# Full two-layer GNN kernel in hand-synchronised Bass: adjacency streamed in column blocks for layer one, skewed normalisation and projection stages, then a second adjacency pass

A Trainium2 kernel in raw Bass, reviewed for correctness before it was run.

## The reference

~~~python
import numpy as np
import jax
import jax.numpy as jnp
def _softmax(x, axis=-1):
    return jax.nn.softmax(x, axis=axis)
def _gelu(x):
    return jax.nn.gelu(x, approximate=True)
def _silu(x):
    return jax.nn.silu(x)
def _sigmoid(x):
    return jax.nn.sigmoid(x)
def _layernorm(x, axis=-1, eps=1e-05):
    m = jnp.mean(x, axis=axis, keepdims=True)
    v = jnp.var(x, axis=axis, keepdims=True)
    return (x - m) / jnp.sqrt(v + eps)
def _scatter_add(tgt, idx, src, axis=0):
    return tgt.at[idx].add(src)
def _segment_sum(src, seg, n):
    return jax.ops.segment_sum(src, seg, n)
kernel_name = 'mk_adj_preln_d2_adj_r2_517814'
def setup_inputs(seed: int=0):
    np.random.seed(seed)
    _w = jnp.asarray
    def _rec_inputs():
        import jax
        import jax.numpy as jnp
        _gk = jax.random.key(seed)
        x = 0.0001732 + 1 * jax.random.normal(jax.random.fold_in(_gk, 1), (5120, 64), jnp.float32)
        _a = jax.random.bernoulli(jax.random.fold_in(_gk, 2), 0.0015625, (5120, 5120))
        _af = _a.astype(jnp.float32)
        _af = _af * jax.random.uniform(jax.random.fold_in(_gk, 3), (5120, 5120), jnp.float32, 0.05, 0.02)
        adj = _af
        return (x, adj)
    x, adj = _rec_inputs()
    def _L0_gnn_setup():
        import jax, jax.numpy as jnp
        import numpy as np
        N_USERS = 2048
        N_ITEMS = 3072
        EMB = 64
        LN_EPS = 1e-05
        key = jax.random.key(seed)
        ks = jax.random.split(key, 10)
        N = N_USERS + N_ITEMS
        ego = jax.random.normal(ks[0], (N, EMB), jnp.float32)
        adj = (jax.random.uniform(ks[1], (N, N), jnp.float32) < 0.01).astype(jnp.float32) * 0.02
        xav = float(np.sqrt(6.0 / (EMB + EMB)))
        W_u = jax.random.uniform(ks[2], (EMB, EMB), jnp.float32, -xav, xav)
        W_i = jax.random.uniform(ks[3], (EMB, EMB), jnp.float32, -xav, xav)
        diag_u = jax.random.uniform(ks[4], (N_USERS,), jnp.float32, 0.99, 1.01)
        diag_i = jax.random.uniform(ks[5], (N_ITEMS,), jnp.float32, 0.99, 1.01)
        par_u = jax.random.uniform(ks[6], (2,), jnp.float32, 0.0, 0.99)
        par_i = jax.random.uniform(ks[7], (2,), jnp.float32, 0.0, 0.99)
        ln_gamma = jnp.ones((EMB,), jnp.float32)
        ln_beta = jnp.zeros((EMB,), jnp.float32)
        return {'ego_embeddings': ego, 'adj': adj, 'W_u': W_u, 'diag_u': diag_u, 'par_u': par_u, 'W_i': W_i, 'diag_i': diag_i, 'par_i': par_i, 'ln_gamma': ln_gamma, 'ln_beta': ln_beta}
    _L0_gnn_all = _L0_gnn_setup()
    _L0_gnn_in = {k: v for k, v in _L0_gnn_all.items() if k in ('W_u', 'diag_u', 'par_u', 'W_i', 'diag_i', 'par_i', 'ln_gamma', 'ln_beta')}
    del _L0_gnn_all
    def _L1_gnn_setup():
        import jax, jax.numpy as jnp
        import numpy as np
        N = 8192
        F = 64
        O = 64
        key = jax.random.key(seed)
        k1, k2, k3 = jax.random.split(key, 3)
        features = jax.random.normal(k1, (N, F), dtype=jnp.float32)
        adj = jax.random.uniform(k2, (N, N), dtype=jnp.float32)
        W = jax.random.normal(k3, (O, 2 * F), dtype=jnp.float32)
        return {'features': features, 'adj': adj, 'W': W}
    _L1_gnn_all = _L1_gnn_setup()
    _L1_gnn_in = {k: v for k, v in _L1_gnn_all.items() if k in ('W',)}
    del _L1_gnn_all
    return {'x': x, 'adj': adj, 'L0_gnn_W_u': _L0_gnn_in['W_u'], 'L0_gnn_diag_u': _L0_gnn_in['diag_u'], 'L0_gnn_par_u': _L0_gnn_in['par_u'], 'L0_gnn_W_i': _L0_gnn_in['W_i'], 'L0_gnn_diag_i': _L0_gnn_in['diag_i'], 'L0_gnn_par_i': _L0_gnn_in['par_i'], 'L0_gnn_ln_gamma': _L0_gnn_in['ln_gamma'], 'L0_gnn_ln_beta': _L0_gnn_in['ln_beta'], 'L1_gnn_W': _L1_gnn_in['W']}
def reference(x, adj, L0_gnn_W_u, L0_gnn_diag_u, L0_gnn_par_u, L0_gnn_W_i, L0_gnn_diag_i, L0_gnn_par_i, L0_gnn_ln_gamma, L0_gnn_ln_beta, L1_gnn_W):
    import jax
    import jax.numpy as jnp
    def _L0_gnn_ref(ego_embeddings, adj, W_u, diag_u, par_u, W_i, diag_i, par_i, ln_gamma, ln_beta):
        import jax, jax.numpy as jnp
        import numpy as np
        N_USERS = 2048
        N_ITEMS = 3072
        EMB = 64
        LN_EPS = 1e-05
        nu = diag_u.shape[0]
        res = ego_embeddings
        ego_u = ego_embeddings[:nu]
        ego_i = ego_embeddings[nu:]
        u = par_u[0] * par_u[1] * (diag_u[:, None] * ego_u @ W_u) + ego_u
        i = par_i[0] * par_i[1] * (diag_i[:, None] * ego_i @ W_i) + ego_i
        e = jnp.concatenate([u, i], axis=0)
        h = adj @ (adj.T @ e)
        mu = jnp.mean(h, axis=-1, keepdims=True)
        var = jnp.var(h, axis=-1, keepdims=True)
        out = (h - mu) * jax.lax.rsqrt(var + LN_EPS) * ln_gamma + ln_beta + res
        return out
    def _L1_gnn_ref(features, adj, W):
        import jax, jax.numpy as jnp
        import numpy as np
        N = 8192
        F = 64
        O = 64
        deg = jnp.sum(adj, axis=1, keepdims=True)
        neigh = adj @ features / (deg + 1.0)
        data = jnp.concatenate([features, neigh], axis=-1)
        return data @ W.T
    h = jnp.maximum(_layernorm(x, axis=-1), 0.0)
    x = x + _L0_gnn_ref(h, adj, L0_gnn_W_u, L0_gnn_diag_u, L0_gnn_par_u, L0_gnn_W_i, L0_gnn_diag_i, L0_gnn_par_i, L0_gnn_ln_gamma, L0_gnn_ln_beta)
    h = jnp.maximum(_layernorm(x, axis=-1), 0.0)
    x = x + _L1_gnn_ref(h, adj, L1_gnn_W)
    return x
_drawn_inputs = setup_inputs
def setup_inputs(seed=0):
    import zlib
    import numpy as np
    out = dict(_drawn_inputs(seed))
    spreads = {'L0_gnn_ln_gamma': (1.0, 0.2), 'L0_gnn_ln_beta': (0.0, 0.1)}
    factors = {}
    for name, (base, spread) in spreads.items():
        noise = np.random.default_rng([zlib.crc32(name.encode()), seed]).standard_normal(out[name].shape)
        drawn = base * np.exp(spread * noise) if base else spread * noise
        out[name] = jnp.asarray(drawn.astype(out[name].dtype))
    for name, factor in factors.items():
        out[name] = (out[name] * factor).astype(out[name].dtype)
    return out
~~~

## The kernel

A first version; none has passed the check yet.

The kernel computes both pre-normalised graph layers in one launch with explicit semaphores on all five engines. The first pass streams adj in ten 512-column blocks, accumulates adj.T @ e, transposes each tile into `kept`, and applies the transposed tiles one block later so that PE, ACT, DVE and DMA overlap. Layer one's norm, layer two's norm and the two weight products then run as a skewed pipeline over five row groups. The last column block, still held in `kept`, contributes its share between groups. The other columns are streamed once more through DVE 32x32 transposes into the final accumulation.

~~~python
from contextlib import ExitStack
import concourse.bass as bass
from concourse import mybir
F32 = mybir.dt.float32
BF16 = mybir.dt.bfloat16
ALU = mybir.AluOpType
ACT = mybir.ActivationFunctionType
AX = mybir.AxisListType
P = 128
N = 5120
D = 64
EPS = 1e-5
NT = N // P
W = 512
CB = W // P
NBLK = N // W
KR = CB
KN = NT - KR
QS = (N - W) // 4
LAST = N - W
BANK = 512
G = BANK // D
NG = NT // G
AG = 2
ASLOTS = 5
BG = 2
BSLOTS = 4
BT = 4
OG = 8
SMALL = 16
EARLY = 8
N_USERS = 2048
KU = (N_USERS - QS) // 32
ORDER = [NG - 1] + list(range(NG - 1))
assert NT % (AG * ASLOTS) == 0 and KN % BT == 0 and 4 * BT % (BG * BSLOTS) == 0 and KN * 32 == QS
def early_after(k):
    return (k - 8) // 4 if k >= 8 and k % 4 == 0 else None
def build(nc, x, adj, W_u, diag_u, par_u, W_i, diag_i, par_i, gamma, beta, W1, out):
    with ExitStack() as ctx:
        def sb(name, shape, dt=F32):
            return ctx.enter_context(nc.sbuf_tensor(name, shape, dt))
        def sem(name):
            return ctx.enter_context(nc.semaphore(name))
        kept = sb("kept", [P, NT, CB, P])
        xr = sb("xr", [P, NT, D])
        eg = sb("eg", [P, NT, D])
        anat = sb("anat", [P, ASLOTS * AG, W])
        bnat = sb("bnat", [P, BSLOTS * BG, QS])
        bT = sb("bT", [P, 2, KN, P])
        tsb = sb("tsb", [P, CB, D])
        ident = sb("ident", [P, P])
        zeros = sb("zeros", [P, BANK], BF16)
        degp = sb("degp", [P, NT, NBLK])
        deg = sb("deg", [P, NT])
        deg1 = sb("deg1", [P, NT])
        rdeg = sb("rdeg", [P, NT])
        dtab = sb("dtab", [NT, 2, P])
        coef = sb("coef", [P, 2, NT])
        par = sb("par", [P, 2, 2])
        parp = sb("parp", [P, 2])
        wui = sb("wui", [P, D])
        wst = sb("wst", [P, 4, P])
        wbd = sb("wbd", [P, 4, D])
        gam = sb("gam", [P, D])
        bet = sb("bet", [P, D])
        eps = sb("eps", [P, 1])
        fT = sb("fT", [P, G // 2, P])
        st = sb("st", [P, 2, G, 6])
        mv = sb("mv", [P, 4, G, 2])
        sd = sb("sd", [P, 4, G])
        rs = sb("rs", [P, 4, G])
        nm = sb("nm", [P, 2, G])
        h0 = bT[:, 0, 0:NT // 2, :].rearrange("p a (b d) -> p (a b) d", b=2)
        h2 = bT[:, 1, 0:G, :].rearrange("p g (s d) -> p g s d", s=2)
        hT = bT[:, 1, G:2 * G, :]
        ps = ctx.enter_context(nc.psum_tensor("ps", [P, 8 * BANK], F32))
        TBANK, TR = NG, NG + 1
        def bank(b, n=BANK):
            return ps[:, b * BANK:b * BANK + n]
        hacc = ps[:, 0:NG * BANK].rearrange("p (k d) -> p k d", d=D)
        tacc = bank(TBANK, CB * D).rearrange("p (c d) -> p c d", d=D)
        def nacc(k):
            at = (k % NG) * BANK + (k // NG) * D
            return ps[:, at:at + D] if isinstance(k, int) else ps[:, bass.ds(at, D)]
        x_landed = sem("x_landed")
        small_landed = sem("small_landed")
        a_landed = [sem(f"a_landed{s}") for s in range(ASLOTS)]
        b_landed = [sem(f"b_landed{s}") for s in range(BSLOTS)]
        out_stored = sem("out_stored")
        consts = sem("consts")
        tabs_T = sem("tabs_T")
        tabs = sem("tabs")
        vec = sem("vec")
        pool_own = sem("pool_own")
        h0_var = sem("h0_var")
        h0_sd = sem("h0_sd")
        h0_rs = sem("h0_rs")
        h0_ready = sem("h0_ready")
        h2_ready = sem("h2_ready")
        h2_T = sem("h2_T")
        hT_ready = sem("hT_ready")
        hw_done = sem("hw_done")
        e_ready = sem("e_ready")
        deg_summed = sem("deg_summed")
        t_done = sem("t_done")
        t_ready = sem("t_ready")
        a2_done = sem("a2_done")
        tile_T = sem("tile_T")
        tile_kept = sem("tile_kept")
        h_done = sem("h_done")
        h_copied = sem("h_copied")
        hn_var = sem("hn_var")
        hn_sd = sem("hn_sd")
        hn_ready = sem("hn_ready")
        x2_ready = sem("x2_ready")
        x2_var = sem("x2_var")
        x2_sd = sem("x2_sd")
        x2_rs = sem("x2_rs")
        f_ready = sem("f_ready")
        f_T = sem("f_T")
        fT_ready = sem("fT_ready")
        y_done = sem("y_done")
        y_added = sem("y_added")
        g_ready = sem("g_ready")
        unit_T = sem("unit_T")
        row_done = sem("row_done")
        row_final = sem("row_final")
        xrb_ready = sem("xrb_ready")
        block = ctx.enter_context(nc.Block())
        def a_landed_count(i, k):
            return (i * (NT // (AG * ASLOTS)) + k // (AG * ASLOTS) + 1) * 64
        @block.sync
        def _(sp):
            for q in range(4):
                sp.dma_start(xr[32 * q:32 * q + 32, 0:KN, :],
                             x[q * QS:(q + 1) * QS, :].rearrange("(k r) d -> r k d", r=32)).then_inc(x_landed, 16)
            sp.dma_start(xr[:, KN:NT, :], x[LAST:N, :].rearrange("(k p) d -> p k d", p=P)).then_inc(x_landed, 16)
            def load_a(i, k, c0):
                n = i * NT + k
                s, y = k // AG % ASLOTS, k % (AG * ASLOTS)
                if not (isinstance(i, int) and n < AG * ASLOTS):
                    freed = n - AG * ASLOTS + AG
                    sp.wait_ge(tile_T, freed)
                    sp.wait_ge(deg_summed, freed)
                for q in (0, 2, 1, 3):
                    if k < KN:
                        src = adj[q * QS + 32 * k:q * QS + 32 * (k + AG), c0].rearrange("(y r) c -> r y c", r=32)
                    else:
                        src = adj[LAST + (k - KN) * P:LAST + (k - KN + AG) * P, c0].rearrange(
                            "(y q r) c -> q r y c", q=4, r=32)[q]
                    sp.dma_start(anat[32 * q:32 * q + 32, y:y + AG, :], src).then_inc(a_landed[s], 16)
            def load_b(i, u, last=False):
                j, R = u // 4, u % 4
                s, y = u // BG % BSLOTS, u % (BG * BSLOTS)
                for q in (0, 2, 1, 3):
                    cols = slice(q * QS, (q + 1) * QS)
                    if last:
                        r0 = LAST + j * P + 32 * R
                        src = adj[r0:r0 + BG * 32, cols].rearrange("(R r) c -> r R c", r=32)
                    else:
                        src = adj[0:LAST, cols].rearrange("(R k r) c -> k r R c", R=4, r=32)[
                            bass.ds(i * BT + j, 1), :, R:R + BG, :].rearrange("k r R c -> (k r) R c")
                    sp.dma_start(bnat[32 * q:32 * q + 32, y:y + BG, :], src).then_inc(b_landed[s], 16)
            for k in range(0, NT, AG):
                load_a(0, k, slice(0, W))
            with sp.Fori(1, NBLK - 1) as i:
                for k in range(0, NT, AG):
                    load_a(i, k, bass.ds(i * W, W))
            for k in range(0, NT, AG):
                load_a(NBLK - 1, k, slice(LAST, N))
                u = early_after(k)
                if u is not None and u % BG == 0:
                    load_b(0, u)
            for u in range(EARLY, 4 * BT, BG):
                sp.wait_ge(unit_T, u - BSLOTS * BG + BG)
                load_b(0, u)
            with sp.Fori(1, KN // BT) as i:
                for u in range(0, 4 * BT, BG):
                    sp.wait_ge(unit_T, i * (4 * BT) + (u - BSLOTS * BG + BG))
                    load_b(i, u)
            for u in range(0, 4 * BT, BG):
                sp.wait_ge(unit_T, KN * 4 + u - BSLOTS * BG + BG)
                load_b(KN // BT, u, last=True)
        @block.gpsimd
        def _(pool):
            nc.gpsimd.memset(ident[:], 0.0).then_inc(pool_own, 1)
            nc.gpsimd.memset(zeros[:], 0.0).then_inc(consts, 1)
            nc.gpsimd.memset(eps[:], EPS).then_inc(consts, 1)
            pool.wait_ge(pool_own, 1)
            nc.gpsimd.affine_select(out=ident[:], in_=ident[:], compare_op=ALU.not_equal, fill=1.0, base=0,
                                    pattern=[[-1, P]], channel_multiplier=1).then_inc(consts, 1)
            own = 1
            pool.wait_ge(tabs, 2)
            pool.wait_ge(small_landed, 16 * SMALL)
            for g in range(NG):
                ks = slice(g * G, g * G + G)
                pool.wait_ge(h0_ready, g + 1)
                if g >= 1:
                    pool.wait_ge(h2_T, g)
                for s in range(2):
                    nc.gpsimd.tensor_tensor(h2[:, :, s, :], h0[:, ks, :],
                                            coef[:, s, ks].unsqueeze(2).to_broadcast([P, G, D]),
                                            ALU.mult).then_inc(h2_ready, 1)
            for g in range(NG):
                ks = slice(g * G, g * G + G)
                nc.gpsimd.tensor_tensor(xr[:, ks, :], xr[:, ks, :], h0[:, ks, :], ALU.add).then_inc(pool_own, 1)
                own += 1
                pool.wait_ge(pool_own, own)
                nc.gpsimd.tensor_tensor(xr[:, ks, :], xr[:, ks, :], bet[:].unsqueeze(1).to_broadcast([P, G, D]),
                                        ALU.add).then_inc(xrb_ready, 1)
            pool.wait_ge(xrb_ready, NG)
            for c, g in enumerate(ORDER):
                ks = slice(g * G, g * G + G)
                pool.wait_ge(hn_ready, c + 1)
                nc.gpsimd.tensor_tensor(eg[:, ks, :], eg[:, ks, :], gam[:].unsqueeze(1).to_broadcast([P, G, D]),
                                        ALU.mult).then_inc(pool_own, 1)
                own += 1
                pool.wait_ge(pool_own, own)
                nc.gpsimd.tensor_tensor(xr[:, ks, :], xr[:, ks, :], eg[:, ks, :], ALU.add).then_inc(x2_ready, 1)
        @block.tensor
        def _(pe):
            pe.wait_ge(consts, 5)
            pe.wait_ge(small_landed, 16 * SMALL)
            for s in range(2):
                nc.tensor.transpose(bank(0)[:, s * NT:(s + 1) * NT], dtab[:, s, :], ident[0:NT, 0:NT])
            for s in range(4):
                mm = nc.tensor.transpose(bank(1)[:, s * P:(s + 1) * P], wst[:, s, :], ident[:])
            mm.then_inc(tabs_T, 1)
            def e_group(g):
                pe.wait_ge(h2_ready, 2 * g + 2)
                if g == 0:
                    pe.wait_ge(tabs, 2)
                if g >= 1:
                    pe.wait_ge(hT_ready, 2 * g)
                for y in range(G):
                    mm = nc.tensor.transpose(ps[:, y * P:(y + 1) * P], h2[:, y, :, :], ident[:])
                mm.then_inc(h2_T, 1)
                pe.wait_ge(hT_ready, 2 * g + 2)
                if g >= 1:
                    pe.wait_ge(e_ready, g)
                for y in range(G):
                    mm = nc.tensor.matmul(bank(2)[:, y * D:(y + 1) * D], hT[:, y, :], wui[:], start=True, stop=True)
                mm.then_inc(hw_done, 1)
            def product_t(i, k):
                n = i * NT + k
                pe.wait_ge(a_landed[k // AG % ASLOTS], a_landed_count(i, k))
                if k == 0 and not (isinstance(i, int) and i == 0):
                    pe.wait_ge(t_ready, i)
                for c in range(CB):
                    mm = nc.tensor.matmul(tacc[:, c, :], anat[:, k % (AG * ASLOTS), c * P:(c + 1) * P], eg[:, k, :],
                                          start=(k == 0 and c == 0), stop=(k == NT - 1), skip_group_check=True)
                if k == NT - 1:
                    mm.then_inc(t_done, 1)
            def product_h(i, k):
                pe.wait_ge(tile_kept, i * NT + k + 1)
                if k == 0:
                    pe.wait_ge(t_ready, i + 1)
                for c in range(CB):
                    mm = nc.tensor.matmul(hacc[:, k, :], kept[:, k, c, :], tsb[:, c, :],
                                          start=False, stop=False, skip_group_check=True)
                return mm
            def transposes(i, k):
                n = i * NT + k
                if not (isinstance(i, int) and n < 2):
                    pe.wait_ge(tile_kept, n - 1)
                for c in range(CB):
                    mm = nc.tensor.transpose(bank(TR + k % 2)[:, c * P:(c + 1) * P],
                                             anat[:, k % (AG * ASLOTS), c * P:(c + 1) * P], ident[:])
                mm.then_inc(tile_T, 1)
            def block_steps(i):
                for k in range(NT - 2):
                    product_t(i, k)
                    product_h(i - 1, k)
                    transposes(i, k)
                product_t(i, NT - 2)
                product_t(i, NT - 1)
                product_h(i - 1, NT - 2)
                product_h(i - 1, NT - 1).then_inc(a2_done, 1)
                transposes(i, NT - 2)
                transposes(i, NT - 1)
            e_group(0)
            for k in range(NT):
                if k % G == 0:
                    pe.wait_ge(e_ready, k // G + 1)
                product_t(0, k)
                transposes(0, k)
                if k % G == 3 and k // G + 1 < NG:
                    e_group(k // G + 1)
            for b in range(NG):
                nc.tensor.matmul(bank(b), zeros[:, 0:P], zeros[:], start=True, stop=False, skip_group_check=True)
            with pe.Fori(1, NBLK - 1) as i:
                block_steps(i)
            block_steps(NBLK - 1)
            pe.wait_ge(t_ready, NBLK)
            for g in ORDER:
                for k in range(g * G, g * G + G):
                    mm = product_h(NBLK - 1, k)
                mm.then_inc(h_done, 1)
            def g_group(c):
                g = ORDER[c]
                pe.wait_ge(f_ready, c + 1)
                if c >= 1:
                    pe.wait_ge(fT_ready, c)
                for y in range(0, G, 2):
                    mm = nc.tensor.transpose(bank(TR)[:, y * D:y * D + P], eg[:, g * G + y:g * G + y + 2, :], ident[:])
                mm.then_inc(f_T, 1)
            def gw_group(c):
                pe.wait_ge(fT_ready, c + 1)
                if c >= 1:
                    pe.wait_ge(y_added, c)
                    pe.wait_ge(g_ready, c)
                for y in range(G):
                    nc.tensor.matmul(bank(TR + 1)[:, y * D:(y + 1) * D], fT[:, y // 2, :], wbd[:, y % 2, :],
                                     start=True, stop=True)
                for y in range(G):
                    mm = nc.tensor.matmul(bank(TBANK)[:, y * D:(y + 1) * D], fT[:, y // 2, :], wbd[:, 2 + y % 2, :],
                                          start=True, stop=True)
                mm.then_inc(y_done, 1)
            def kept_share(k):
                for c in range(CB):
                    nc.tensor.matmul(nacc(k), kept[:, k, c, :], eg[:, KN + c, :],
                                     start=(k < NG and c == 0), stop=False, skip_group_check=True)
            for c in range(NG):
                g_group(c)
                gw_group(c)
                if c == 0:
                    pe.wait_ge(h_copied, NG)
                    pe.wait_ge(g_ready, 1)
                if c >= 1:
                    for k in range((c - 1) * 10, c * 10):
                        kept_share(k)
            pe.wait_ge(g_ready, NG)
            with pe.Fori(0, NT // BT) as i:
                for j in range(BT):
                    k = i * BT + j
                    pe.wait_ge(unit_T, k * 4 + 4)
                    for kk in range(KN):
                        mm = nc.tensor.matmul(nacc(k), bT[:, j % 2, kk, :], eg[:, kk, :],
                                              start=False, stop=(kk == KN - 1), skip_group_check=True)
                    mm.then_inc(row_done, 1)
        @block.scalar
        def _(act):
            def small(dst, src):
                act.dma_start(dst, src).then_inc(small_landed, 16)
            act.wait_ge(consts, 4)
            small(dtab[0:KN, 0, 0:32], diag_u[0:QS].rearrange("(k r) -> k r", r=32))
            small(dtab[0:KU, 0, 32:64], diag_u[QS:N_USERS].rearrange("(k r) -> k r", r=32))
            small(dtab[KU:KN, 1, 32:64], diag_i[0:2 * QS - N_USERS].rearrange("(k r) -> k r", r=32))
            for q in (2, 3):
                small(dtab[0:KN, 1, 32 * q:32 * q + 32],
                      diag_i[q * QS - N_USERS:(q + 1) * QS - N_USERS].rearrange("(k r) -> k r", r=32))
            small(dtab[KN:NT, 1, :], diag_i[LAST - N_USERS:].rearrange("(k p) -> k p", p=P))
            small(par[:, 0, :], par_u.partition_broadcast(P))
            small(par[:, 1, :], par_i.partition_broadcast(P))
            small(wui[0:D, :], W_u)
            small(wui[D:P, :], W_i)
            for s in range(2):
                small(wst[0:D, 2 * s, 0:D], W1[:, s * D:(s + 1) * D])
                small(wst[0:D, 2 * s + 1, D:P], W1[:, s * D:(s + 1) * D])
            small(gam[:], gamma.partition_broadcast(P))
            small(bet[:], beta.partition_broadcast(P))
            def h0_std(g):
                act.wait_ge(h0_var, g + 1)
                nc.scalar.activation(sd[:, g % 2, :], mv[:, g % 2, :, 1], ACT.Sqrt, bias=eps[:]).then_inc(h0_sd, 1)
            def h0_relu(g):
                act.wait_ge(h0_rs, g + 1)
                for y in range(G):
                    a = nc.scalar.activation(h0[:, g * G + y, :], xr[:, g * G + y, :], ACT.Relu,
                                             bias=nm[:, g % 2, y:y + 1], scale=rs[:, g % 2, y:y + 1])
                a.then_inc(h0_ready, 1)
            def hT_copy(g):
                act.wait_ge(h2_T, g + 1)
                if g >= 1:
                    act.wait_ge(hw_done, g)
                for s in range(2):
                    nc.scalar.copy(hT[:, s * (G // 2):(s + 1) * (G // 2), :],
                                   bank(s).rearrange("p (y r) -> p y r", r=P)).then_inc(hT_ready, 1)
            def keep(i, k):
                act.wait_ge(tile_T, i * NT + k + 1)
                nc.scalar.copy(kept[:, k, :, :], bank(TR + k % 2).rearrange("p (c r) -> p c r", r=P)
                               ).then_inc(tile_kept, 1)
            def copy_t(i, first=False):
                act.wait_ge(t_done, i + 1)
                if not first:
                    act.wait_ge(a2_done, i)
                nc.scalar.copy(tsb[:], tacc).then_inc(t_ready, 1)
            act.wait_ge(consts, 5)
            h0_std(0)
            h0_relu(0)
            h0_std(1)
            hT_copy(0)
            h0_relu(1)
            for k in range(NT):
                keep(0, k)
                if k % G == 3:
                    g = k // G + 1
                    if g < NG:
                        hT_copy(g)
                    if g + 1 < NG:
                        h0_std(g + 1)
                        h0_relu(g + 1)
            copy_t(0, first=True)
            with act.Fori(1, NBLK - 1) as i:
                for k in range(NT - 2):
                    keep(i, k)
                copy_t(i)
                keep(i, NT - 2)
                keep(i, NT - 1)
            for k in range(NT - 2):
                keep(NBLK - 1, k)
            copy_t(NBLK - 1)
            keep(NBLK - 1, NT - 2)
            keep(NBLK - 1, NT - 1)
            for c, g in enumerate(ORDER):
                act.wait_ge(h_done, c + 1)
                nc.scalar.copy(eg[:, g * G:(g + 1) * G, :], hacc[:, g * G:(g + 1) * G, :]).then_inc(h_copied, 1)
            def std(c, which, have, give):
                act.wait_ge(have, c + 1)
                nc.scalar.activation(sd[:, which, :], mv[:, which, :, 1], ACT.Sqrt, bias=eps[:]).then_inc(give, 1)
            for s in range(NG + 4):
                if s < NG:
                    std(s, s % 2, hn_var, hn_sd)
                c = s - 2
                if 0 <= c < NG:
                    std(c, 2 + c % 2, x2_var, x2_sd)
                    act.wait_ge(x2_rs, c + 1)
                    g = ORDER[c]
                    for y in range(G):
                        a = nc.scalar.activation(eg[:, g * G + y, :], xr[:, g * G + y, :], ACT.Relu,
                                                 bias=nm[:, c % 2, y:y + 1], scale=rs[:, 2 + c % 2, y:y + 1])
                    a.then_inc(f_ready, 1)
                c = s - 2
                if 0 <= c < NG:
                    act.wait_ge(f_T, c + 1)
                    if c >= 1:
                        act.wait_ge(y_done, c)
                    nc.scalar.copy(fT[:], bank(TR).rearrange("p (y r) -> p y r", r=P)).then_inc(fT_ready, 1)
                c = s - 3
                if 0 <= c < NG:
                    g = ORDER[c]
                    act.wait_ge(y_done, c + 1)
                    nc.scalar.copy(eg[:, g * G:(g + 1) * G, :],
                                   bank(TBANK).rearrange("p (y d) -> p y d", d=D)).then_inc(g_ready, 1)
            for k in range(0, KN, OG):
                m = min(OG, KN - k)
                act.wait_ge(row_final, k + m)
                for q in range(4):
                    act.dma_start(out[q * QS + 32 * k:q * QS + 32 * (k + m), :].rearrange("(y r) d -> r y d", r=32),
                                  xr[32 * q:32 * q + 32, k:k + m, :]).then_inc(out_stored, 16)
            act.wait_ge(row_final, NT)
            act.dma_start(out[LAST:N, :].rearrange("(k p) d -> p k d", p=P), xr[:, KN:NT, :]).then_inc(out_stored, 16)
            act.wait_ge(out_stored, 16 * (4 * ((KN + OG - 1) // OG) + 1))
        @block.vector
        def _(dve):
            own = [0]
            def link(ins):
                own[0] += 1
                ins.then_inc(vec, 1)
                dve.wait_ge(vec, own[0])
            nc.vector.memset(dtab[:], 0.0).then_inc(consts, 1)
            nc.vector.memset(wst[:], 0.0).then_inc(consts, 1)
            dve.wait_ge(small_landed, 16 * SMALL)
            link(nc.vector.tensor_tensor(parp[:], par[:, :, 0], par[:, :, 1], ALU.mult))
            dve.wait_ge(tabs_T, 1)
            nc.vector.tensor_copy(wbd[:], bank(1).rearrange("p (s c) -> p s c", c=P)[:, :, 0:D]).then_inc(tabs, 1)
            nc.vector.tensor_tensor(coef[:], bank(0, 2 * NT).rearrange("p (s k) -> p s k", s=2),
                                    parp[:].unsqueeze(2).to_broadcast([P, 2, NT]), ALU.mult).then_inc(tabs, 1)
            def moments(src, which, give):
                for y in range(G):
                    ins = nc.vector.bn_stats(st[:, which % 2, y, :], src[:, y, :])
                link(ins)
                for y in range(G):
                    ins = nc.vector.bn_aggr(mv[:, which, y, :], st[:, which % 2, y, :])
                ins.then_inc(give, 1)
            def reciprocal(which, have, c):
                dve.wait_ge(have, c + 1)
                link(nc.vector.reciprocal(rs[:, which, :], sd[:, which, :]))
            def neg_mean(slot, which, give):
                nc.vector.scalar_tensor_tensor(out=nm[:, slot, :], in0=mv[:, which, :, 0], scalar=-1.0,
                                               in1=rs[:, which, :], op0=ALU.mult, op1=ALU.mult).then_inc(give, 1)
            def h0_moments(g):
                moments(xr[:, g * G:(g + 1) * G, :], g % 2, h0_var)
            def h0_scale(g):
                reciprocal(g % 2, h0_sd, g)
                if g >= 2:
                    dve.wait_ge(h0_ready, g - 1)
                neg_mean(g % 2, g % 2, h0_rs)
            def make_e(g):
                dve.wait_ge(hw_done, g + 1)
                dve.wait_ge(h0_ready, g + 1)
                nc.vector.tensor_tensor(eg[:, g * G:(g + 1) * G, :], bank(2).rearrange("p (y d) -> p y d", d=D),
                                        h0[:, g * G:(g + 1) * G, :], ALU.add).then_inc(e_ready, 1)
            def row_sum(i, k):
                dve.wait_ge(a_landed[k // AG % ASLOTS], a_landed_count(i, k))
                nc.vector.tensor_reduce(degp[:, k, bass.ds(i, 1)], anat[:, k % (AG * ASLOTS), :], AX.X, ALU.add
                                        ).then_inc(deg_summed, 1)
            dve.wait_ge(x_landed, 16 * 5)
            h0_moments(0)
            h0_moments(1)
            h0_scale(0)
            h0_scale(1)
            make_e(0)
            for k in range(NT):
                row_sum(0, k)
                g = k // G + 1
                if k % G == 0 and g + 1 < NG:
                    dve.wait_ge(h0_ready, g)
                    h0_moments(g + 1)
                if k % G == 1 and g + 1 < NG:
                    h0_scale(g + 1)
                if k % G == 3 and g < NG:
                    make_e(g)
            with dve.Fori(1, NBLK - 1) as i:
                for k in range(NT):
                    row_sum(i, k)
            def unit(k, R, j):
                u = 4 * j + R
                loads = (k - j) * 4 // (BG * BSLOTS) + u // (BG * BSLOTS) + 1
                dve.wait_ge(b_landed[u // BG % BSLOTS], loads * 64)
                nc.vector.transpose(bT[:, j % 2, :, 32 * R:32 * R + 32], bnat[:, u % (BG * BSLOTS), :]
                                    ).then_inc(unit_T, 1)
            for k in range(NT):
                row_sum(NBLK - 1, k)
                if early_after(k) is not None:
                    u = early_after(k)
                    if u == 0:
                        dve.wait_ge(xrb_ready, NG)
                    unit(u // 4, u % 4, u // 4)
            dve.wait_ge(deg_summed, NBLK * NT)
            link(nc.vector.tensor_reduce(deg[:], degp[:], AX.X, ALU.add))
            link(nc.vector.tensor_scalar(deg1[:], deg[:], 1.0, None, ALU.add))
            link(nc.vector.reciprocal(rdeg[:], deg1[:]))
            for s in range(NG + 4):
                if s < NG:
                    g = ORDER[s]
                    dve.wait_ge(h_copied, s + 1)
                    moments(eg[:, g * G:(g + 1) * G, :], s % 2, hn_var)
                c = s - 2
                if 0 <= c < NG:
                    g = ORDER[c]
                    dve.wait_ge(x2_ready, c + 1)
                    moments(xr[:, g * G:(g + 1) * G, :], 2 + c % 2, x2_var)
                if s < NG:
                    g = ORDER[s]
                    reciprocal(s % 2, hn_sd, s)
                    for y in range(G):
                        ins = nc.vector.tensor_scalar(eg[:, g * G + y, :], eg[:, g * G + y, :],
                                                      mv[:, s % 2, y, 0:1], rs[:, s % 2, y:y + 1],
                                                      ALU.subtract, ALU.mult)
                    ins.then_inc(hn_ready, 1)
                if 0 <= c < NG:
                    reciprocal(2 + c % 2, x2_sd, c)
                    if c >= 2:
                        dve.wait_ge(f_ready, c - 1)
                    neg_mean(c % 2, 2 + c % 2, x2_rs)
                c = s - 3
                if 0 <= c < NG:
                    g = ORDER[c]
                    dve.wait_ge(y_done, c + 1)
                    dve.wait_ge(f_ready, c + 1)
                    nc.vector.tensor_tensor(xr[:, g * G:(g + 1) * G, :],
                                            bank(TR + 1).rearrange("p (y d) -> p y d", d=D),
                                            xr[:, g * G:(g + 1) * G, :], ALU.add).then_inc(y_added, 1)
            def finish(k):
                row = xr[:, bass.ds(k, 1), :].rearrange("p k d -> p (k d)")
                nc.vector.scalar_tensor_tensor(out=row, in0=nacc(k), scalar=rdeg[:, bass.ds(k, 1)], in1=row,
                                               op0=ALU.mult, op1=ALU.add).then_inc(row_final, 1)
            dve.wait_ge(y_added, NG)
            def row_tile(k, j):
                dve.wait_ge(row_done, k - 1)
                unit(k, 0, j)
                finish(k - 2)
                for R in range(1, 4):
                    unit(k, R, j)
            for k in (2, 3):
                row_tile(k, k)
            with dve.Fori(1, NT // BT) as i:
                for j in range(BT):
                    row_tile(i * BT + j, j)
            for k in (NT - 2, NT - 1):
                dve.wait_ge(row_done, k + 1)
                finish(k)
_INS = ['x', 'adj', 'L0_gnn_W_u', 'L0_gnn_diag_u', 'L0_gnn_par_u', 'L0_gnn_W_i', 'L0_gnn_diag_i',
        'L0_gnn_par_i', 'L0_gnn_ln_gamma', 'L0_gnn_ln_beta', 'L1_gnn_W']
def kernel(**inputs):
    import numpy as _np
    import concourse.bacc as _bacc
    from concourse import mybir as _mybir
    from concourse.bass_utils import run_bass_kernel_spmd as _run
    nc = _bacc.Bacc("TRN2", target_bir_lowering=False, num_devices=1)
    arrays, args = {}, []
    for name in _INS:
        a = _np.ascontiguousarray(inputs[name])
        arrays[f"in_{name}"] = a
        args.append(nc.dram_tensor(f"in_{name}", a.shape, _mybir.dt.from_np(a.dtype), kind="ExternalInput").ap())
    args.append(nc.dram_tensor("out", (N, D), _mybir.dt.float32, kind="ExternalOutput").ap())
    build(nc, *args)
    r = _run(nc, [arrays], core_ids=[0])
    return r.results[0]["out"]
~~~

## The check

The check is the build for the chip, then a run in the instruction-level simulator with its race detector on. The run must end, and the outputs must be finite and agree with the reference within bounds. The ways it can end:

A. it passes
B. a data race: two accesses to the same memory (SBUF, PSUM or DRAM) that nothing orders, a PSUM bank conflict among them
C. a semaphore race: a wait that different increments can meet, or an increment or clear that is not ordered with a wait and can change what the wait sees
D. deadlock or hang: instructions wait on each other for ever, whether the build finds the cycle, the simulator stops, or the run times out
E. NaN or inf turns up in an output or on the way
F. wrong values: finite, but they differ from the reference by more than the check allows
G. a read of memory that was never written or still holds another tile's data, or an access out of bounds
H. the build refuses the kernel: no space, an operand or instruction that the hardware rules do not allow, or a check of the builder such as low-precision accumulation
I. the chip stops the program with an error

## The review, before the run

**Space and layout.** The SBUF tensors add up to about 209.5 KB per partition against roughly 213 KB usable. All eight PSUM banks are assigned. Tile k < 36 holds row `q*QS + 32k + r` on partition `32q + r`. The loads, the diagonal table (KU = 28), the DVE-transposed `bT` and the stores agree on this. The `wbd` halves and the `wui` stacking are right.

**First pass.**
- Slot reuse of `anat` is gated by `tile_T` and `deg_summed` at n-8. Each slot's `a_landed` counts 64 per load.
- `kept[:, k]` is overwritten only after `transposes(i, k)`, which PE issues after `product_h(i - 1, k)`.
- `tsb` is guarded by `t_done` and `a2_done`, and the bank 5 restart by `t_ready`.
- Banks 6 and 7 are freed through `tile_kept` at n-1.
- The zero matmuls into banks 0-4 follow `e_ready` 5 and `hT_ready` 10. The `start=False` sums therefore begin on written zeros.
- The h0 interleave closes. DVE waits at k=1 for `h0_sd` 3, which ACT gives after `keep(0, 3)`. That needs only preloaded tiles.

**Second adjacency pass.** `unit_T`, `b_landed` and `row_done` counts agree for all 160 units. `bT` overlays `h0`, `h2` and `hT`; it is reused only after `xrb_ready` 5 and `hw_done` 5. `finish(k - 2)` reads a different bank from the one PE is writing. The store count is 21 DMAs, which matches the final wait.

**The skewed middle stage deserves the least trust.** On ACT, the relu and the `fT` copy both use `c = s - 2`, and the copy of the projected values uses `c = s - 3`. Traced with numbers:
- s=2, c=0: ACT gives `f_ready` 1, waits for `f_T` 1 and gives `fT_ready` 1. It copies no projected group, since s-3 is negative.
- PE c=0: `g_group(0)` gives `f_T` 1 and `gw_group(0)` gives `y_done` 1. PE then executes `pe.wait_ge(h_copied, NG)`, which is met, and `pe.wait_ge(g_ready, 1)`.
- s=3: ACT gives `f_ready` 2 for c=1, then reaches `act.wait_ge(f_T, c + 1)` with value 2. Only after that does it reach the c=0 copy carrying `.then_inc(g_ready, 1)`.

`f_T` 2 comes only from `g_group(1)`, which PE issues after its `g_ready` 1 wait. `g_ready` 1 comes only from the ACT copy behind the `f_T` 2 wait. PE waits on ACT and ACT waits on PE. No other instruction increments either semaphore.

DVE finishes s=3 with `y_added` 1 and stops at s=4 on `hn_sd` 5. Pool has no more to do than DVE gives it. SP stops on `unit_T`, because DVE issues no unit beyond the early eight. The run cannot end.

`gw_group(1)` already waits for `g_ready` 1 after `g_group(1)` has been issued. Without the explicit wait in the c == 0 branch this chain would advance.

**Second doubt.** `act.wait_ge(consts, 4)` guards DMAs into `dtab` and `wst`. Pool gives three of the five increments and DVE two. Four can be reached by Pool's three plus `dtab`, with the `wst` memset unfinished. The ten small DMAs issued first make actual damage unlikely. A strict detector could still report the wait, or the memset against the DMA, long before the hang. A tracker that joins whatever increments arrived may pass it if `wst` is fourth, and Pool's later `affine_select` makes that plausible.

**Build doubts.** `nacc` computes `k % NG` and `k // NG` on a loop expression with NG = 5. Some PE transposes take 3-D inputs, and the DVE transpose writes a 3-D strided output. Nothing shown rules these out.

**Numerics.** The data path is fp32 throughout; bf16 is used only for zeros. Variance goes through `bn_stats`, with eps inside the Sqrt.

Chances: A 1%, B 6%, C 15%, D 62%, E 1%, F 2%, G 2%, H 10%, I 1%.
Forecast: D

## The result

The version failed with a semaphore race.

~~~text
SemaphoreRace: Activation (I-3750) waits for semaphore $112 consts >= 4, which can be met by Pool (I-1052) (incremented it to 1), DVE (I-4309) (incremented it to 2), Pool (I-1053) (incremented it to 3), DVE (I-4310) (incremented it to 4) and also by Pool (I-1052) (incremented it to 1), DVE (I-4309) (incremented it to 2), Pool (I-1053) (incremented it to 3), Pool (I-1055) (incremented it to 5): on hardware the wait may pass after either.
~~~

## The repair

A later version passed the same check. Against the failing version:

~~~diff
--- before.py
+++ after.py
@@ -65,7 +65,7 @@
         bet = sb("bet", [P, D])
         eps = sb("eps", [P, 1])
         fT = sb("fT", [P, G // 2, P])
-        st = sb("st", [P, 2, G, 6])
+        st = sb("st", [P, 4, G, 6])
         mv = sb("mv", [P, 4, G, 2])
         sd = sb("sd", [P, 4, G])
         rs = sb("rs", [P, 4, G])
@@ -87,6 +87,7 @@
         a_landed = [sem(f"a_landed{s}") for s in range(ASLOTS)]
         b_landed = [sem(f"b_landed{s}") for s in range(BSLOTS)]
         out_stored = sem("out_stored")
+        zeroed = sem("zeroed")
         consts = sem("consts")
         tabs_T = sem("tabs_T")
         tabs = sem("tabs")
@@ -219,7 +220,7 @@
                 nc.gpsimd.tensor_tensor(xr[:, ks, :], xr[:, ks, :], eg[:, ks, :], ALU.add).then_inc(x2_ready, 1)
         @block.tensor
         def _(pe):
-            pe.wait_ge(consts, 5)
+            pe.wait_ge(consts, 3)
             pe.wait_ge(small_landed, 16 * SMALL)
             for s in range(2):
                 nc.tensor.transpose(bank(0)[:, s * NT:(s + 1) * NT], dtab[:, s, :], ident[0:NT, 0:NT])
@@ -323,10 +324,9 @@
             for c in range(NG):
                 g_group(c)
                 gw_group(c)
-                if c == 0:
+                if c >= 1:
                     pe.wait_ge(h_copied, NG)
                     pe.wait_ge(g_ready, 1)
-                if c >= 1:
                     for k in range((c - 1) * 10, c * 10):
                         kept_share(k)
             pe.wait_ge(g_ready, NG)
@@ -342,7 +342,7 @@
         def _(act):
             def small(dst, src):
                 act.dma_start(dst, src).then_inc(small_landed, 16)
-            act.wait_ge(consts, 4)
+            act.wait_ge(zeroed, 2)
             small(dtab[0:KN, 0, 0:32], diag_u[0:QS].rearrange("(k r) -> k r", r=32))
             small(dtab[0:KU, 0, 32:64], diag_u[QS:N_USERS].rearrange("(k r) -> k r", r=32))
             small(dtab[KU:KN, 1, 32:64], diag_i[0:2 * QS - N_USERS].rearrange("(k r) -> k r", r=32))
@@ -384,7 +384,7 @@
                 if not first:
                     act.wait_ge(a2_done, i)
                 nc.scalar.copy(tsb[:], tacc).then_inc(t_ready, 1)
-            act.wait_ge(consts, 5)
+            act.wait_ge(consts, 3)
             h0_std(0)
             h0_relu(0)
             h0_std(1)
@@ -457,8 +457,8 @@
                 own[0] += 1
                 ins.then_inc(vec, 1)
                 dve.wait_ge(vec, own[0])
-            nc.vector.memset(dtab[:], 0.0).then_inc(consts, 1)
-            nc.vector.memset(wst[:], 0.0).then_inc(consts, 1)
+            nc.vector.memset(dtab[:], 0.0).then_inc(zeroed, 1)
+            nc.vector.memset(wst[:], 0.0).then_inc(zeroed, 1)
             dve.wait_ge(small_landed, 16 * SMALL)
             link(nc.vector.tensor_tensor(parp[:], par[:, :, 0], par[:, :, 1], ALU.mult))
             dve.wait_ge(tabs_T, 1)
@@ -467,10 +467,10 @@
                                     parp[:].unsqueeze(2).to_broadcast([P, 2, NT]), ALU.mult).then_inc(tabs, 1)
             def moments(src, which, give):
                 for y in range(G):
-                    ins = nc.vector.bn_stats(st[:, which % 2, y, :], src[:, y, :])
+                    ins = nc.vector.bn_stats(st[:, which, y, :], src[:, y, :])
                 link(ins)
                 for y in range(G):
-                    ins = nc.vector.bn_aggr(mv[:, which, y, :], st[:, which % 2, y, :])
+                    ins = nc.vector.bn_aggr(mv[:, which, y, :], st[:, which, y, :])
                 ins.then_inc(give, 1)
             def reciprocal(which, have, c):
                 dve.wait_ge(have, c + 1)
~~~

## Which parts matter

Each of these was run through the same check:

- only the part of the repair at lines 222 to 329 (from `pe.wait_ge(consts, 5)`) of the failing version: failed with a semaphore race ("SemaphoreRace: PE (I-1118) waits for semaphore $112 consts >= 3, which can be met by Pool (I-1052) (incremented it to 1), DVE (I-4315) (incremented it to 2), Pool (I-1053) (incremented it to 3) and also by Pool (I-1052) (incremented it to 1), Pool (I-1053) (incremented it to 3), Pool (I-1055) (incremented it to 5): on hardware the wait may pass after either.")
- the repair without its part at lines 68 to 68 (from `st = sb("st", [P, 2, G, 6])`) of the failing version: was refused by the build ("IndexError: index 2 for dimension 1 is out of range [0, 2) for [128, 2, 8, 6]. Note bass does not support negative indexing. /   line 597, in kernel: build(nc, *args) /   line 453, in build: @block.vector")
- the repair without its part at lines 222 to 329 (from `pe.wait_ge(consts, 5)`) of the failing version: deadlocked ("DeadlockException: Deadlock detected! / simulate(): machine quiescent with 29 timeline(s) still parked — deadlock: /   core 0 I-1060: parked on SemWait { wait: SyncWait { sync_type: semaphore, id: 115, ant_name: Some("tabs"), wait_mode: sem_ge_imm, wait_value: Some(2), wait_reg: None }, receive_overhead_ns: 8 }")
- the repair without its part at lines 345 to 345 (from `act.wait_ge(consts, 4)`) of the failing version: deadlocked ("DeadlockException: Deadlock detected! / simulate(): machine quiescent with 18 timeline(s) still parked — deadlock: /   core 0 I-1060: parked on SemWait { wait: SyncWait { sync_type: semaphore, id: 115, ant_name: Some("tabs"), wait_mode: sem_ge_imm, wait_value: Some(2), wait_reg: None }, receive_overhead_ns: 8 }")
- the repair without its part at lines 387 to 387 (from `act.wait_ge(consts, 5)`) of the failing version: deadlocked ("DeadlockException: Deadlock detected! / simulate(): machine quiescent with 11 timeline(s) still parked — deadlock: /   core 0 I-1061: parked on SemWait { wait: SyncWait { sync_type: semaphore, id: 121, ant_name: Some("h0_ready"), wait_mode: sem_ge_imm, wait_value: Some(1), wait_reg: None }, receive_overhead_ns: 35 }")
- the repair without its part at lines 460 to 473 (from `nc.vector.memset(dtab[:], 0.0).then_inc(consts, 1)`) of the failing version: failed with a semaphore race ("SemaphoreRace: PE (I-1118) waits for semaphore $113 consts >= 3, which can be met by Pool (I-1052) (incremented it to 1), DVE (I-4315) (incremented it to 2), Pool (I-1053) (incremented it to 3) and also by Pool (I-1052) (incremented it to 1), Pool (I-1053) (incremented it to 3), Pool (I-1055) (incremented it to 5): on hardware the wait may pass after either.")

## Why

**The fault.** Five increments go to `consts`. Pool gives three, in this order: the `zeros` memset, the `eps` memset and the `affine_select` on `ident`. DVE gives two: `nc.vector.memset(dtab[:], 0.0).then_inc(consts, 1)` and then the same for `wst`. ACT starts with `act.wait_ge(consts, 4)` and then issues DMAs into `dtab` and `wst`. The wait therefore has to mean that both DVE memsets are finished, but it asks for any four of five.

Each engine's increments come in its own order, so four can be reached in two ways:
- `zeros`, `eps`, `dtab`, `wst`;
- `zeros`, `eps`, `affine_select`, `dtab`.

The second leaves the `wst` memset unfinished. These are the two lists in the message. In code order, Pool I-1052, I-1053 and I-1055 are its three increments, and DVE I-4309 and I-4310 are the two memsets. In the simulated run `wst` was fourth and `affine_select` fifth. The tool still objects, because nothing orders those two increments against each other. The waits for 5 on PE and ACT are free of this, since 5 is the whole total.

**What removes it.** The DVE memsets now increment a new semaphore, `zeroed`, and ACT waits with `act.wait_ge(zeroed, 2)`. Two is that semaphore's full count, so the wait cannot pass without both memsets. This cures the ordering and does not merely silence the check. `consts` keeps Pool's three increments, so the other two waits, which asked for 5, are lowered to 3. PE still follows the memsets, because the small DMAs are issued after `zeroed` 2 and PE waits on `small_landed`.

The runs of parts show that these edits belong together:
- With only the part at lines 222 to 329, PE waits for 3 while five increments still exist. The report now names PE's wait; ACT's wait for 4 is unchanged and still ambiguous.
- Without the part at 460 to 473, the memsets stay on `consts`. The same race on PE is reported.
- Without the part at 222 to 329, 345 or 387, a wait for 5, 4 or 5 faces a total of 3. In the first two, Pool is parked on `tabs`: DVE gives `tabs` after `tabs_T`, and PE gives `tabs_T` only after its `consts` and `small_landed` waits. In the third, ACT's wait stands before its h0 work, and Pool is parked on `h0_ready`.

A smaller edit, `act.wait_ge(consts, 5)` in place of 4, would also ask for the full total (not run).

**What is unrelated to the message.** The change from `if c == 0:` to `if c >= 1:` removes a separate cycle that the code shows. On PE, `pe.wait_ge(g_ready, 1)` at c = 0 stands before `g_group(1)`, which gives `f_T` 2. On ACT at s = 3, the wait for `f_T` 2 stands before the copy that gives `g_ready` 1. Each waits for the other. No run isolates this: the run without that part also kept `pe.wait_ge(consts, 5)` and stopped at the start.

The `st` change is also separate. Before it, `which % 2` put the h and x2 statistics of one step into the same slot, and a `bn_stats` could follow the other's `bn_aggr` with no wait on it. Leaving out only the larger shape gives an IndexError, which shows only that the shape and the index go together.

**Not settled.** No run repairs the semaphores alone, so the evidence shows neither the hang nor any complaint about `st`.

## On a chip

By the code, the wait can pass on a chip while the `wst` memset is still unfinished, and that memset could then write zeros over weights a DMA had landed. The tool message says that on hardware the wait may pass after either set of increments. Ten other small DMAs are issued before the first one into `wst`, so the window looks narrow, and no chip run is shown.

## The review in hindsight

The review named the cause and chose another letter. Its second doubt says "Four can be reached by Pool's three plus `dtab`, with the `wst` memset unfinished", which is the second list in the tool message.

The step that went wrong is "A tracker that joins whatever increments arrived may pass it if `wst` is fourth". It allowed that the verdict might depend on the order in one run. `wst` was indeed fourth, and the wait was still reported. The case was defined as a wait that different increments can meet, and its own count of two sets already satisfied that. "The ten small DMAs issued first make actual damage unlikely" is a correct count but concerns damage, not whether the wait is ambiguous.

The second slip was one of order. The review itself noted that a report could come "long before the hang". This wait is the first instruction of the ACT block, while the traced cycle lies after all ten column blocks. With both found, the earlier one should have taken the forecast.

The deadlock trace follows from the code, and the repair changes exactly that branch, but no run reaches it.

## What to carry to other kernels

For every semaphore that several engines increment, list the sets of increments that can reach each wait value, keeping the order of each engine's own compute instructions and any order that other waits impose; DMAs issued by one engine do not complete in a guaranteed order. A value below the total is ambiguous as soon as two sets fit, even if the simulated run always takes one. Give each group of producers its own semaphore, wait for its full count, and recompute every wait on the old semaphore: here a forgotten 4 or 5 against a total of 3 deadlocked. When two faults are found, forecast the one that the check reaches first.
